# A change to a kernel

A Trainium2 kernel in raw Bass. Each change is traced through the code before it is run; then its result is given, and at the end why.

## The inputs

From the reference program:

~~~python
kernel_name = 'mk_adj_ffn_d1_adj_r2_4898e6'
~~~

The reference program's inputs, by name, type and shape:

~~~text
x: float32 [2048, 256]
adj: float32 [2048, 2048]
L0_gnn_W: float32 [512, 256]
L0_gnn_a_w: float32 [256]
L0_gnn_a_b: float32 []
L0_gnn_fc_w: float32 [256, 256]
L0_gnn_fc_b: float32 [256]
L0_ffn_Wg: float32 [256, 8]
L0_ffn_bg: float32 [8]
L0_ffn_W1: float32 [8, 256, 1024]
L0_ffn_b1: float32 [8, 1024]
L0_ffn_W2: float32 [8, 1024, 256]
L0_ffn_b2: float32 [8, 256]
~~~

## The kernel

This version passes the check below. Parts that the changes do not touch are left out, as marked.

~~~python
from contextlib import ExitStack
import concourse.bass as bass
from concourse import mybir
F32 = mybir.dt.float32
F32R = mybir.dt.float32r
I32 = mybir.dt.int32
ALU = mybir.AluOpType
ACT = mybir.ActivationFunctionType
AXIS = mybir.AxisListType.X
P = 128
SLOPE = 0.2
MASKED = -9000000000000000.0
LN_EPS = 1e-05
GATE_EPS = 0.01
BANK = 512
def graph_attention_experts(nc, x, adj, gnn_w, a_w, a_b, fc_w, fc_b, gate_w, gate_b, w1, b1, w2, b2, out):
    N, D = x.shape
    E, _, FF = w1.shape
    T = N // P
    DB = D // P
    FB = FF // P
    QUADS = N // BANK
    JQ = BANK // P
    TOPK = 2
    PAIRS = TOPK * N
    TILE = 2 * P
    PAIR_TILES = (PAIRS - E) // TILE + E
    SLOTS = 2 * PAIR_TILES
    TE = T * E
# ... lines 30 to 35 stand in the diff
    with ctx:
        def sb(name, shape, dt=F32):
            return ctx.enter_context(nc.sbuf_tensor(name, shape, dt))
        def sem(name):
            return ctx.enter_context(nc.semaphore(name))
        ident = sb("ident", [P, P])
        ones = sb("ones", [P, P])
        below = sb("below", [P, P])
        same_expert = sb("same_expert", [P, E])
# ... lines 45 to 50 stand in the diff
        stats = sb("stats", [P, T, 6])
        moments = sb("moments", [P, T, 2])
# ... lines 53 to 59 stand in the diff
        e_max = sb("e_max", [P, 2])
        neg_max = sb("neg_max", [P, 2])
        half_sums = sb("half_sums", [P, T, 2])
        row_sum = sb("row_sum", [P, T])
        row_rcp = sb("row_rcp", [P, T])
        ab_col = sb("ab_col", [P, 1])
        gate_ws = sb("gate_ws", [P, DB, E])
        gate_bs = sb("gate_bs", [P, E])
        b1_cols = sb("b1_cols", [P, E * FB])
        b2_parts = sb("b2_parts", [B2K, D], F32R)
# ... lines 70 to 72 left out
        tile_expert = sb("tile_expert", [1, PAIR_TILES], I32)
# ... lines 74 to 79 left out
        def at(name, offset, shape, dt=F32):
            return nc.alloc_sbuf_tensor_at(name, shape, dt, offset=base + offset)
        K = 1024
        w1_sb = at("w1_sb", 0, [P, E, DB, FF])
        LOW = E * DB * FF * 4
        w2_sb = at("w2_sb", LOW, [P, E, FB, D])
        A = LOW + E * FB * D * 4
        B, C, X, Z = A + 16 * K, A + 32 * K, A + 48 * K, A + 64 * K
        v_hi = at("v_hi", LOW, [P, T, D], F32R)
        v_lo = at("v_lo", LOW + 16 * K, [P, T, D], F32R)
        s2_rows = at("s2_rows", LOW + 32 * K, [P, N])
        adj_sb = at("adj_sb", LOW + 40 * K, [P, 2, N])
        relu_part = at("relu_part", LOW + 56 * K, [P, N])
        z = at("z", A, [P, 2, N])
        probs = at("probs", B, [P, 2, N])
# ... lines 95 to 122 stand in the diff
        gates2 = routing("gates2", [P, T, E])
        first = routing("first", [P, T, E])
# ... lines 125 to 133 left out
        top_w = routing("top_w", [P, TOPK, T])
# ... lines 135 to 141 left out
        part = routing("part", [P, 2, TOPK, T])
        ended = routing("ended", [P, PAIR_TILES, E - 1])
        ended_sum = routing("ended_sum", [P, PAIR_TILES])
# ... lines 145 to 147 left out
        in_row = at("in_row", B, [P, TOPK * T, P])
        in_slot = at("in_slot", Z, [P, TOPK * T, SLOTS])
        slot_vals = at("slot_vals", A, [P, TOPK * T, 2, SLOTS])
# ... lines 151 to 154 left out
        w1_hi = at("w1_hi", C, [P, DB, FF], F32R)
        w1_lo = at("w1_lo", C + 8 * K, [P, DB, FF], F32R)
        xt_hi = at("xt_hi", X, [P, 2, DB, TILE], F32R)
        xt_lo = at("xt_lo", X + 4 * K, [P, 2, DB, TILE], F32R)
        h_full = at("h_full", X + 8 * K, [P, 2, BANK])
# ... lines 160 to 180 stand in the diff
        attn_psum = sem("attn_psum"); rcp_ready = sem("rcp_ready"); x1_ready = sem("x1_ready")
# ... lines 182 to 191 stand in the diff
        w1_hi_ready = sem("w1_hi_ready"); w1_lo_ready = sem("w1_lo_ready")
        w2_hi_ready = sem("w2_hi_ready"); w2_lo_ready = sem("w2_lo_ready")
        h_psum = sem("h_psum"); h_full_ready = sem("h_full_ready")
        h_hi_ready = sem("h_hi_ready"); h_lo_ready = sem("h_lo_ready"); h_used = sem("h_used")
        y_ready = sem("y_ready")
        adj_tiles = adj.rearrange("(t p) j -> p t j", p=P)
        x_tiles = x.rearrange("(t p) d -> p t d", p=P)
        out_tiles = out.rearrange("(t p) d -> p t d", p=P)
        xn2_tiles = xn2_dram.rearrange("(t p) d -> p t d", p=P)
# ... lines 201 to 207 stand in the diff
        block = ctx.enter_context(nc.Block())
        @block.sync
# ... lines 210 to 221 stand in the diff
            sp.wait_ge(b2_zero, 1)
            sp.dma_start(b2_rows[0:E, :], b2).then_inc(late_in, 16)
            sp.dma_start(b2_rows[32:B2K, :], b2).then_inc(late_in, 16)
            sp.dma_start(gate_ws[:, :, :], gate_w.rearrange("(b p) e -> p b e", p=P)).then_inc(late_in, 16)
            sp.dma_start(gate_bs[:, :], gate_b.unsqueeze(0).to_broadcast([P, E])).then_inc(late_in, 16)
# ... lines 227 to 235 left out
            for half in range(DB):
                sp.dma_start(w1_sb[:, E - 1, half, :], w1_view[:, E - 1, half, :]).then_inc(w1_in, 16)
            for g in range(XG):
                ts = slice(g * T // XG, (g + 1) * T // XG)
                sp.wait_ge(x1_ready, (g + 1) * T // XG)
                sp.dma_start(out_tiles[:, ts, :], x_sb[:, ts, :]).then_inc(out_init, 16)
# ... lines 242 to 253 stand in the diff
        def _(pool):
            steps = [0]
            def after(instruction):
                instruction.then_inc(pool_step, 1)
                steps[0] += 1
# ... lines 259 to 264 stand in the diff
                               pattern=[[-1, P]], channel_multiplier=1).then_inc(consts, 1)
            pool.affine_select(out=below[:, :], in_=ones[:, :], compare_op=ALU.is_gt, fill=0.0, base=0,
# ... lines 267 to 298 left out
            with pool.Fori(1, T // 2) as k:
                for par in range(2):
                    total(2 * k + par - 2)
# ... lines 302 to 307 stand in the diff
                pool.tensor_copy(gather_now[:, par, :], gather_idx[:, bass.ds(2 * t, 2)]).then_inc(gather_cols, 1)
                pool.wait_ge(xn2_out, 16 * XG)
# ... lines 310 to 346 left out
        def evict_turned(eng, stage, unit, copy, done, dst):
            g, b = unit // DB, unit % DB
            eng.wait_ge(xt_turned, stage * DB * QUADS + unit + 1)
            copy(dst[:, b, g * BANK:(g + 1) * BANK], turn_bank[unit % 4][:, :]).then_inc(done, 1)
        @block.scalar
# ... lines 352 to 360 stand in the diff
                               scale=(1 - SLOPE) / SLOPE, bias=s1_pos[:, bass.ds(t, 1)]).then_inc(relu_ready, 1)
            def relu(t, par, half):
                cols = slice(half * N // 2, (half + 1) * N // 2)
                act.activation(relu_part[:, cols], z[:, par, cols], ACT.Relu, scale=(1 - SLOPE) / SLOPE,
                               bias=s1_pos[:, bass.ds(t, 1)]).then_inc(relu_ready, 1)
            def exponent(t, par, half):
                cols = slice(half * N // 2, (half + 1) * N // 2)
                act.wait_ge(e_ready, 2 * t + half + 1)
                if half == 0:
                    act.wait_ge(neg_max_ready, t + 1)
                if not isinstance(t, int) or t > 1:
                    act.wait_ge(turned, 4 * t + 2 * half - 6)
                act.activation(probs[:, par, cols], z[:, par, cols], ACT.Exp, bias=neg_max[:, par:par + 1],
                               accum_out=half_sums[:, bass.ds(t, 1), half]).then_inc(probs_ready, 1)
            def round_turned(t, q):
                act.wait_ge(turned, 4 * t + q + 1)
                copy(pt_hi[:, q, :], turn_bank[q][:, :]).then_inc(pt_hi_ready, 1)
            def attention(t, par):
                static = isinstance(t, int)
                here = not static or t >= 0
                following = not static or t + 1 < T
                ahead = not static or t + 2 < T
                if following:
                    exponent(t + 1, 1 - par, 0)
                if here:
                    round_turned(t, 2)
                if ahead:
                    relu_row(t + 2, par)
                    relu(t + 2, par, 0)
                if here:
                    round_turned(t, 3)
                if following:
                    exponent(t + 1, 1 - par, 1)
                if following:
                    round_turned(t + 1, 0)
                if ahead:
# ... lines 397 to 433 stand in the diff
            def expert_of(t):
                return act.value_load(tile_expert[0:1, bass.ds(t, 1)], min_val=0, max_val=E - 1)
            def round_w1(t, c, e):
                cols = slice(c * FF // 2, (c + 1) * FF // 2)
# ... lines 438 to 502 left out
        def _(vec):
            steps = [0]
            def after(instruction):
# ... lines 506 to 531 stand in the diff
                vec.tensor_tensor_reduce(products[:, b, :], gnn_ws[:, b, :], aw_rows[:, :], 1.0, 0.0,
                                         ALU.mult, ALU.add, dst).then_inc(proj_step, 1)
            vec.wait_ge(proj_step, 2 * DB)
            vec.wait_ge(consts, CONSTS)
# ... lines 536 to 565 stand in the diff
                    .then_inc(mask_ready, 1)
            def masked(t):
                vec.wait_ge(mask_ready, t + 1)
                if not isinstance(t, int) or t > 1:
                    vec.wait_ge(probs_ready, 2 * t - 2)
            def spread_s2(t, par):
                vec.tensor_tensor_reduce(z[:, par, :], adj_sb[:, par, :], s2_rows[:, :], 1.0, -3.0e38,
                                         ALU.add, ALU.max, z_max[:, par:par + 1]).then_inc(z_ready, 1)
            def rest_turned(t, q):
                vec.wait_ge(pt_hi_ready, 4 * t + q + 1)
                vec.tensor_tensor(pt_lo[:, q, :], turn_bank[q][:, :], pt_hi[:, q, :].bitcast(F32), ALU.subtract)\
                    .then_inc(pt_lo_ready, 1)
            def finish_rows(t, par):
                vec.wait_ge(sum_ready, t + 1)
                vec.reciprocal(row_rcp[:, bass.ds(t, 1)], row_sum[:, bass.ds(t, 1)]).then_inc(rcp_ready, 1)
                vec.wait_ge(attn_psum, t + 1)
                vec.wait_ge(rcp_ready, t + 1)
                vec.scalar_tensor_tensor(x_sb[:, bass.ds(t, 1), :], attn_bank[par][:, 0:D].unsqueeze(1),
                                         row_rcp[:, bass.ds(t, 1)], x_sb[:, bass.ds(t, 1), :],
                                         ALU.mult, ALU.add).then_inc(x1_ready, 1)
            def attention(t, par, half):
# ... lines 587 to 593 stand in the diff
                    finish_rows(t - 1, 1 - par)
# ... lines 595 to 600 stand in the diff
                    rest_turned(t + 1, 0)
                if ahead:
# ... lines 603 to 627 stand in the diff
            after(vec.tensor_reduce(norm[:, :], logits[:, :, :], AXIS, ALU.max))
            vec.tensor_tensor(logits[:, :, :], logits[:, :, :], grid(norm[:, :], 2), ALU.subtract)\
# ... lines 630 to 667 left out
                                    ALU.logical_shift_right))
            after(vec.tensor_copy(part[:, :, :, :], part_int[:, :, :, :]))
# ... lines 670 to 694 stand in the diff
            after(vec.tensor_scalar(gather_f[:, :], slot_token[:, :], -1.0, 0.0, ALU.add, ALU.max))
            vec.tensor_copy(gather_idx[:, :], gather_f[:, :]).then_inc(tables, 1)
# ... lines 697 to 710 stand in the diff
                vec.tensor_tensor(w2_lo[:, rows, :].unsqueeze(1), w2_sb[:, bass.ds(e, 1), rows, :],
                                  w2_hi[:, rows, :].bitcast(F32).unsqueeze(1), ALU.subtract).then_inc(w2_lo_ready, 1)
            def rest_x(t, par):
                vec.wait_ge(x_hi_ready, t + 1)
                vec.tensor_tensor(xt_lo[:, par, :, :], xt_bank[par][:, :].rearrange("p (b n) -> p b n", b=DB),
                                  xt_hi[:, par, :, :].bitcast(F32), ALU.subtract).then_inc(x_lo_ready, 1)
# ... lines 717 to 731 left out
            def step(t, par):
                static = isinstance(t, int)
                if not static or 0 <= t < PAIR_TILES:
                    select_bias(t)
                    e = expert_of(t)
                    rest_w2(t, 0, e)
# ... lines 738 to 750 stand in the diff
                    split_hidden(t + 1, 2)
                    split_hidden(t + 1, 3)
# ... lines 753 to 756 left out
                    step(2 * k + par, par)
            for t in range(2 * (PAIR_TILES // 2 - 1), PAIR_TILES):
# ... lines 759 to 793 stand in the diff
                if not isinstance(t, int) or t > 0:
                    pe.wait_ge(pt_lo_ready, 4 * t + q - 3)
                for j in range(JQ):
                    c = (JQ * q + j) * P
                    mm = pe.transpose(turn_bank[q][:, j * P:(j + 1) * P], probs[:, par, c:c + P], ident[:, :])
                mm.then_inc(turned, 1)
            def attend(t, par, q):
# ... lines 801 to 803 left out
                for j in range(JQ):
# ... lines 805 to 807 left out
                    for n, (left, right) in enumerate(passes):
                        mm = pe.matmul(attn_bank[par][:, 0:D], left[:, q, cols], right[:, block_j, :],
                                       start=(block_j == 0 and n == 0), stop=(block_j == T - 1 and n == 2))
                if q == QUADS - 1:
                    mm.then_inc(attn_psum, 1)
            def attention(t, par):
                for q in range(QUADS):
# ... lines 815 to 823 stand in the diff
                for par in range(2):
# ... lines 825 to 838 stand in the diff
            hot = chosen[:, :, :].rearrange("p t e -> p (t e)")
            pe.matmul(wide_bank[0][:, 0:P], hot, ones[:, :], start=True, stop=True).then_inc(totals_psum, 1)
            pe.matmul(attn_bank[1][:, 0:TE], below[:, :], hot, start=True, stop=False)
            pe.wait_ge(totals_ready, 1)
            pe.matmul(attn_bank[1][:, 0:TE], totals[:, :], earlier[:, :, :].rearrange("p t e -> p (t e)"),
# ... lines 844 to 851 stand in the diff
            mm.then_inc(slots_psum, 1)
            def turn_x(t, par, half):
                pe.wait_ge(rows_in[par], 32 * half + 32)
# ... lines 855 to 921 left out
        args.append(nc.dram_tensor(name, a.shape, mybir.dt.from_np(a.dtype), kind="ExternalInput").ap())
    shape = arrays["x"].shape
# ... lines 924 to 926 left out
~~~

## The check

Each version is built for the chip and then run in the instruction-level simulator with its race detector on. The run must end, and the outputs must be finite and agree with the reference within bounds. A version can fail by a data race, a semaphore race, a deadlock, NaN or inf, wrong values, a read of memory that it has not written, or a refusal by the build. The simulator fills memory that was never written with NaN and refuses most reads of bytes that still belong to an earlier tile.

## Change 1, to the kernel above

~~~diff
--- before.py
+++ after.py
@@ -30,6 +30,9 @@
     NO_TOKEN = 2.0 * N
     HBANKS = FB // 2
     B2K = 32 + E
+    FCK = 33
+    EARLY_ROWS, LATE_ROWS = slice(0, T - 2), slice(T - 2, T)
+    HOTS = 4
     CONSTS = 8
     assert D == 256 and N == 2048 and FB == 8 and TE == P
     ctx = ExitStack()
@@ -45,6 +48,7 @@
         earlier = sb("earlier", [P, T, E])
         column = sb("column", [P, P])
         minus_one = sb("minus_one", [P, 1])
+        table_scratch = sb("table_scratch", [P, 1])
         token = sb("token", [P, T])
         expert_id = sb("expert_id", [P, E])
         tile_limits = sb("tile_limits", [P, E])
@@ -53,7 +57,7 @@
         spread = sb("spread", [P, T])
         rstd = sb("rstd", [P, T])
         newton = sb("newton", [P, T])
-        s1 = sb("s1", [P, T])
+        centre = sb("centre", [P, T])
         s1_pos = sb("s1_pos", [P, T])
         z_max = sb("z_max", [P, 2])
         relu_max = sb("relu_max", [P, 2])
@@ -95,28 +99,38 @@
         pt_hi = at("pt_hi", C, [P, QUADS, BANK], F32R)
         pt_lo = at("pt_lo", C + 8 * K, [P, QUADS, BANK], F32R)
         x_sb = at("x_sb", X, [P, T, D])
-        fc_ext = at("fc_ext", A, [P, DB, D + 1])
-        gnn_ws = at("gnn_ws", A + 3 * K, [P, 2 * DB, D])
-        aw_rows = at("aw_rows", A + 7 * K, [P, D])
-        fcb_rows = at("fcb_rows", A + 8 * K, [P, D])
-        c2_cols = at("c2_cols", A + 9 * K, [P, DB])
-        c2_wide = at("c2_wide", A + 10 * K, [P, DB, P])
-        products = at("products", A + 11 * K, [P, 2 * DB, D])
-        v_full = at("v_full", Z, [P, 2, D])
+        xn_t = at("xn_t", 32 * K, [P, DB, N])
+        early = [48 * K]
+        def spare(name, shape, dt=F32):
+            size = 4
+            for n in shape[1:]:
+                size *= n
+            offset = early[0]
+            early[0] = offset + (size + 31) // 32 * 32
+            assert early[0] <= LOW
+            return at(name, offset, shape, dt)
+        fc_ext = spare("fc_ext", [P, DB, D + 1])
+        gnn_ws = spare("gnn_ws", [P, 2 * DB, D])
+        aw_rows = spare("aw_rows", [P, D])
+        products = spare("products", [P, 2 * DB, D])
+        c2_cols = spare("c2_cols", [P, DB])
+        c2_wide = spare("c2_wide", [P, DB, P])
+        fcb_raw = spare("fcb_raw", [FCK, D])
+        fcb_parts = spare("fcb_parts", [FCK, D], F32R)
+        ones_r = spare("ones_r", [FCK, P], F32R)
         b2_rows = at("b2_rows", Z + 3 * K, [B2K, D])
         b1_raw = at("b1_raw", Z + 2 * K, [E * FB, P])
         xn = at("xn", B, [P, T, D])
-        xn_t = at("xn_t", C, [P, DB, N])
         xn2 = at("xn2", A, [P, T, D])
         xn2_t = at("xn2_t", B, [P, DB, N])
-        rt = [C]
+        rt = [X]
         def routing(name, shape, dt=F32):
             size = 4
             for n in shape[1:]:
                 size *= n
             offset = rt[0]
             rt[0] = offset + (size + 31) // 32 * 32
-            assert rt[0] <= X
+            assert rt[0] <= Z
             return at(name, offset, shape, dt)
         logits = routing("logits", [P, T, E])
         gates = routing("gates", [P, T, E])
@@ -160,21 +174,22 @@
         y_sb = at("y_sb", X + 12 * K, [P, 2, 2, D])
         x_rows = at("x_rows", Z, [P, 2, 2, D])
         bank = [ctx.enter_context(nc.psum_tensor(f"bank{i}", [P, BANK], F32)) for i in range(8)]
-        turn_bank, attn_bank, wide_bank = bank[0:4], bank[4:6], bank[6:8]
+        turn_bank, attn_bank, wide_bank, value_bank = bank[0:4], bank[4:6], bank[6:8], bank[4:8]
         h_bank, y_bank, xt_bank = bank[0:4], bank[4:6], bank[6:8]
         xn2_dram = nc.dram_tensor("xn2_dram", [N, D], F32).ap()
-        x_in = sem("x_in"); small_in = sem("small_in"); late_in = sem("late_in")
+        x_in = [sem(f"x_in{g}") for g in range(4)]; small_in = sem("small_in"); late_in = sem("late_in")
         adj_in = [sem("adj_in0"), sem("adj_in1")]
         w1_in = sem("w1_in"); w2_in = sem("w2_in"); xn2_out = sem("xn2_out"); out_init = sem("out_init")
         rows_in = [sem("rows_in0"), sem("rows_in1")]; added = sem("added")
         consts = sem("consts"); pool_step = sem("pool_step")
         proj_step = sem("proj_step"); c_ready = sem("c_ready")
-        ln_var = sem("ln_var"); ln_std = sem("ln_std"); ln_step = sem("ln_step"); ln_done = sem("ln_done"); xn_ready = sem("xn_ready")
+        ln_var = sem("ln_var"); ln_std = sem("ln_std"); ln_step = sem("ln_step"); ln_done = sem("ln_done"); xn_odd = sem("xn_odd"); xn_even = sem("xn_even"); centre_ready = sem("centre_ready")
         xt_turned = sem("xt_turned"); xt_even = sem("xt_even"); xt_odd = sem("xt_odd")
         s2_psum = sem("s2_psum"); s2_ready = sem("s2_ready")
-        v_psum = sem("v_psum"); v_added = sem("v_added"); v_hi_ready = sem("v_hi_ready"); v_ready = sem("v_ready")
+        bias_zero = sem("bias_zero"); bias_hi = sem("bias_hi"); bias_ready = sem("bias_ready")
+        v_psum = sem("v_psum"); v_hi_ready = sem("v_hi_ready"); v_ready = sem("v_ready")
         b1_turned = sem("b1_turned"); b1_ready = sem("b1_ready")
-        s1_ready = sem("s1_ready"); s1_raw = sem("s1_raw")
+        s1_ready = sem("s1_ready"); preloaded = sem("preloaded")
         mask_ready = sem("mask_ready"); z_ready = sem("z_ready"); relu_ready = sem("relu_ready")
         e_max_ready = sem("e_max_ready"); e_ready = sem("e_ready"); probs_ready = sem("probs_ready"); sum_ready = sem("sum_ready")
         turned = sem("turned"); pt_hi_ready = sem("pt_hi_ready"); pt_lo_ready = sem("pt_lo_ready")
@@ -182,10 +197,10 @@
         logits_psum = sem("logits_psum"); route = sem("route"); exp_ready = sem("exp_ready")
         logits_shifted = sem("logits_shifted"); weights_ready = sem("weights_ready")
         chosen_ready = sem("chosen_ready"); totals_psum = sem("totals_psum"); totals_ready = sem("totals_ready")
-        position_psum = sem("position_psum"); onehots = sem("onehots"); slots_psum = sem("slots_psum")
+        position_psum = sem("position_psum"); slots_hot = sem("slots_hot"); rows_hot = sem("rows_hot"); pos_ready = sem("pos_ready"); vals_ready = sem("vals_ready"); slots_psum = sem("slots_psum")
         neg_max_ready = sem("neg_max_ready"); b2_zero = sem("b2_zero"); b2_hi = sem("b2_hi"); b2_lo = sem("b2_lo")
         b2_selected = sem("b2_selected"); routed_b1 = sem("routed_b1")
-        tables = sem("tables"); experts_known = sem("experts_known"); xn2_ready = sem("xn2_ready")
+        tables = sem("tables"); experts_known = sem("experts_known"); one_rows = sem("one_rows")
         pool_passed = sem("pool_passed")
         gather_cols = sem("gather_cols"); add_cols = sem("add_cols")
         xt_psum = sem("xt_psum"); x_hi_ready = sem("x_hi_ready"); x_lo_ready = sem("x_lo_ready")
@@ -201,7 +216,7 @@
         w1_view = w1.rearrange("e (b p) f -> p e b f", p=P)
         w2_view = w2.rearrange("e (b p) d -> p e b d", p=P)
         XG = 4
-        SMALL = 5
+        SMALL = 6
         LATE = 5
         def per_expert(ap, n=T):
             return ap.unsqueeze(2).to_broadcast([P, n, E])
@@ -210,12 +225,14 @@
         def _(sp):
             for g in range(XG):
                 ts = slice(g * T // XG, (g + 1) * T // XG)
-                sp.dma_start(x_sb[:, ts, :], x_tiles[:, ts, :]).then_inc(x_in, 16)
+                sp.dma_start(x_sb[:, ts, :], x_tiles[:, ts, :]).then_inc(x_in[g], 16)
             sp.dma_start(gnn_ws[:, :, :], gnn_w.rearrange("(b p) f -> p b f", p=P)).then_inc(small_in, 16)
             sp.dma_start(aw_rows[:, :], a_w.unsqueeze(0).to_broadcast([P, D])).then_inc(small_in, 16)
-            sp.dma_start(fcb_rows[:, :], fc_b.unsqueeze(0).to_broadcast([P, D])).then_inc(small_in, 16)
             sp.dma_start(fc_ext[:, :, 0:D], fc_w.rearrange("(b p) f -> p b f", p=P)).then_inc(small_in, 16)
             sp.dma_start(ab_col[:, :], a_b.unsqueeze(0).to_broadcast([P, 1])).then_inc(small_in, 16)
+            sp.wait_ge(bias_zero, 1)
+            sp.dma_start(fcb_raw[0:1, :], fc_b.unsqueeze(0)).then_inc(small_in, 16)
+            sp.dma_start(fcb_raw[32:33, :], fc_b.unsqueeze(0)).then_inc(small_in, 16)
             for t in range(2):
                 sp.dma_start(adj_sb[:, t, :], adj_tiles[:, t, :]).then_inc(adj_in[t], 16)
             sp.dma_start(b1_raw[:, :], b1.rearrange("e (b p) -> (e b) p", p=P)).then_inc(late_in, 16)
@@ -242,12 +259,13 @@
             sp.wait_ge(attn_psum, T)
             sp.wait_ge(e_ready, 2 * T)
             sp.wait_ge(z_ready, T)
+            for g in range(XG):
+                ts = slice(g * T // XG, (g + 1) * T // XG)
+                sp.wait_ge(xn_even, T // 2 + 2 * g + 2)
+                sp.wait_ge(xn_odd, T // 2 + 2 * g + 2)
+                sp.dma_start(xn2_tiles[:, ts, :], xn2[:, ts, :]).then_inc(xn2_out, 16)
             for e in range(E):
                 sp.dma_start(w2_sb[:, e, :, :], w2_view[:, e, :, :]).then_inc(w2_in, 16)
-            for g in range(XG):
-                ts = slice(g * T // XG, (g + 1) * T // XG)
-                sp.wait_ge(xn2_ready, (g + 1) * T // XG)
-                sp.dma_start(xn2_tiles[:, ts, :], xn2[:, ts, :]).then_inc(xn2_out, 16)
             sp.wait_ge(out_init, 16 * XG)
             sp.wait_ge(added, 32 * PAIR_TILES)
         @block.gpsimd
@@ -259,6 +277,7 @@
                 pool.wait_ge(pool_step, steps[0])
             pool.memset(ident[:, :], 0.0).then_inc(pool_step, 1)
             pool.memset(ones[:, :], 1.0).then_inc(pool_step, 1)
+            pool.memset(fcb_raw[:, :], 0.0).then_inc(bias_zero, 1)
             pool.wait_ge(pool_step, 2)
             steps[0] = 2
             pool.affine_select(out=ident[:, :], in_=ident[:, :], compare_op=ALU.not_equal, fill=1.0, base=0,
@@ -302,6 +321,18 @@
                     leaky(2 * k + par, par)
             total(T - 2)
             total(T - 1)
+            kt = TOPK * T
+            top_w_pairs = top_w[:, :, :].rearrange("p k t -> p (k t)").unsqueeze(2).to_broadcast([P, kt, SLOTS])
+            pool.wait_ge(xn2_out, 16 * XG)
+            for g in range(HOTS):
+                ks = slice(g * kt // HOTS, (g + 1) * kt // HOTS)
+                ts = slice(g * kt // HOTS % T, g * kt // HOTS % T + kt // HOTS)
+                pool.wait_ge(slots_hot, g + 1)
+                pool.tensor_tensor(slot_vals[:, ks, 0, :], in_slot[:, ks, :],
+                                   token[:, ts].unsqueeze(2).to_broadcast([P, kt // HOTS, SLOTS]), ALU.mult)\
+                    .then_inc(vals_ready, 1)
+                pool.tensor_tensor(slot_vals[:, ks, 1, :], in_slot[:, ks, :], top_w_pairs[:, ks, :], ALU.mult)\
+                    .then_inc(vals_ready, 1)
             pool.wait_ge(tables, 3)
             pool.wait_ge(slots_psum, 1)
             def gather(t, par):
@@ -352,9 +383,16 @@
         def _(act):
             def copy(dst, src):
                 return act.activation(dst, src, ACT.Copy)
-            def square_root(stage):
-                act.wait_ge(ln_var, stage + 1)
-                act.activation(spread[:, :], newton[:, :], ACT.Sqrt).then_inc(ln_std, 1)
+            def square_root(n, ts):
+                act.wait_ge(ln_var, n)
+                act.activation(spread[:, ts], newton[:, ts], ACT.Sqrt).then_inc(ln_std, 1)
+            def preload(func, n):
+                act.wait_ge(preloaded, n)
+                act.activation(table_scratch[:, :], minus_one[:, :] if func == ACT.Exp else ones[:, 0:1], func)\
+                    .then_inc(preloaded, 1)
+            def normalise(t, dst, done):
+                act.activation(dst[:, t, :], x_sb[:, t, :], ACT.Identity, scale=rstd[:, t:t + 1],
+                               bias=centre[:, t:t + 1]).then_inc(done, 1)
             def relu_row(t, par):
                 act.wait_ge(z_ready, t + 1)
                 act.activation(relu_max[:, par:par + 1], z_max[:, par:par + 1], ACT.Relu,
@@ -397,37 +435,70 @@
                     relu(t + 2, par, 1)
                 if following:
                     round_turned(t + 1, 1)
-            square_root(0)
+            square_root(1, slice(0, T))
+            act.wait_ge(centre_ready, 1)
+            for t in range(1, T, 2):
+                normalise(t, xn, xn_odd)
             for unit in range(0, DB * QUADS, 2):
                 evict_turned(act, 0, unit, copy, xt_even, xn_t)
+            preload(ACT.Exp, 0)
             for c in range(QUADS):
                 act.wait_ge(s2_psum, c + 1)
                 act.activation(s2_rows[:, c * BANK:(c + 1) * BANK], wide_bank[c % 2][:, :], ACT.Copy, scale=SLOPE)\
                     .then_inc(s2_ready, 1)
-            for t in range(T):
-                act.wait_ge(v_added, 2 * t + 2)
-                copy(v_hi[:, t, :], v_full[:, t % 2, :]).then_inc(v_hi_ready, 1)
+            def round_value(t):
+                act.wait_ge(v_psum, t + 1)
+                copy(v_hi[:, t, :], value_bank[t % 4][:, 0:D]).then_inc(v_hi_ready, 1)
+            for t in range(0, 2):
+                round_value(t)
             act.wait_ge(s1_ready, 1)
             relu_row(0, 0)
-            for half in range(2):
-                relu(0, 0, half)
-            for t in range(-1, 2):
+            relu(0, 0, 0)
+            for t in range(2, 4):
+                round_value(t)
+            relu(0, 0, 1)
+            for t in range(4, 8):
+                round_value(t)
+            exponent(0, 0, 0)
+            act.wait_ge(s1_ready, 2)
+            relu_row(1, 1)
+            relu(1, 1, 0)
+            for t in range(8, 10):
+                round_value(t)
+            exponent(0, 0, 1)
+            for t in range(10, 13):
+                round_value(t)
+            round_turned(0, 0)
+            for t in range(13, T):
+                round_value(t)
+            relu(1, 1, 1)
+            round_turned(0, 1)
+            act.wait_ge(s1_ready, T)
+            for t in range(0, 2):
                 attention(t, t % 2)
             with act.Fori(1, T // 2 - 2) as k:
                 for par in range(2):
                     attention(2 * k + par, par)
-            for t in range(T - 4, T):
+            for t in range(T - 4, T - 1):
                 attention(t, t % 2)
-            square_root(1)
-            for unit in range(0, DB * QUADS, 2):
+            square_root(2, EARLY_ROWS)
+            attention(T - 1, 1)
+            act.wait_ge(centre_ready, 2)
+            for t in range(1, T - 2, 2):
+                normalise(t, xn2, xn_odd)
+            square_root(3, LATE_ROWS)
+            evict_turned(act, 1, 0, copy, xt_even, xn2_t)
+            act.wait_ge(centre_ready, 3)
+            normalise(T - 1, xn2, xn_odd)
+            for unit in range(2, DB * QUADS, 2):
                 evict_turned(act, 1, unit, copy, xt_even, xn2_t)
+            preload(ACT.Exp, 1)
             act.wait_ge(logits_shifted, 1)
             act.activation(gates2[:, :, :], logits[:, :, :], ACT.Exp).then_inc(exp_ready, 1)
             act.wait_ge(totals_psum, 1)
             copy(totals[:, :], wide_bank[0][:, 0:P]).then_inc(totals_ready, 1)
             act.wait_ge(b1_turned, 1)
             copy(b1_cols[:, :], wide_bank[1][:, 0:E * FB]).then_inc(b1_ready, 1)
-            act.wait_ge(tables, 3)
             act.wait_ge(experts_known, 1)
             act.wait_ge(w1_in, 16 * DB * E)
             act.wait_ge(b1_ready, 1)
@@ -506,26 +577,34 @@
                 instruction.then_inc(route, 1)
                 steps[0] += 1
                 vec.wait_ge(route, steps[0])
-            def layer_norm(stage, dst):
-                for t in range(T):
-                    if stage == 0 and t % (T // XG) == 0:
-                        vec.wait_ge(x_in, 16 * XG)
-                    vec.bn_stats(stats[:, t, :], x_sb[:, t, :]).then_inc(ln_step, 1)
-                for t in range(T):
+            def row_moments(stage, ts):
+                for t in range(T)[ts]:
                     vec.wait_ge(ln_step, stage * T + t + 1)
-                    bn = vec.bn_aggr(moments[:, t, :], stats[:, t, :])
-                    bn.then_inc(ln_done, 1)
-                vec.wait_ge(ln_done, (stage + 1) * T)
-                vec.tensor_scalar(newton[:, :], moments[:, :, 1], LN_EPS, None, ALU.add).then_inc(ln_var, 1)
-                vec.wait_ge(ln_std, stage + 1)
-                after(vec.reciprocal(rstd[:, :], spread[:, :]))
-                after(vec.tensor_tensor(spread[:, :], rstd[:, :], rstd[:, :], ALU.mult))
-                after(vec.tensor_tensor(spread[:, :], spread[:, :], newton[:, :], ALU.mult))
-                after(vec.tensor_scalar(spread[:, :], spread[:, :], -0.5, 1.5, ALU.mult, ALU.add))
-                after(vec.tensor_tensor(rstd[:, :], rstd[:, :], spread[:, :], ALU.mult))
-                for t in range(T):
-                    vec.tensor_scalar(dst[:, t, :], x_sb[:, t, :], moments[:, t, 0:1], rstd[:, t:t + 1],
-                                      ALU.subtract, ALU.mult).then_inc(xn2_ready if stage else xn_ready, 1)
+                    vec.bn_aggr(moments[:, t, :], stats[:, t, :]).then_inc(ln_done, 1)
+                vec.wait_ge(ln_done, stage * T + ts.stop)
+                vec.tensor_scalar(newton[:, ts], moments[:, ts, 1], LN_EPS, None, ALU.add).then_inc(ln_var, 1)
+            def inverse_root(n, ts):
+                vec.wait_ge(ln_std, n)
+                after(vec.reciprocal(rstd[:, ts], spread[:, ts]))
+                after(vec.tensor_tensor(spread[:, ts], rstd[:, ts], rstd[:, ts], ALU.mult))
+                after(vec.tensor_tensor(spread[:, ts], spread[:, ts], newton[:, ts], ALU.mult))
+                after(vec.tensor_scalar(spread[:, ts], spread[:, ts], -0.5, 1.5, ALU.mult, ALU.add))
+                after(vec.tensor_tensor(rstd[:, ts], rstd[:, ts], spread[:, ts], ALU.mult))
+                vec.scalar_tensor_tensor(centre[:, ts], moments[:, ts, 0], -1.0, rstd[:, ts], ALU.mult, ALU.mult)\
+                    .then_inc(centre_ready, 1)
+            def normalise(t, dst):
+                vec.tensor_scalar(dst[:, t, :], x_sb[:, t, :], moments[:, t, 0:1], rstd[:, t:t + 1],
+                                  ALU.subtract, ALU.mult).then_inc(xn_even, 1)
+            def statistics(t):
+                vec.bn_stats(stats[:, bass.ds(t, 1), :], x_sb[:, bass.ds(t, 1), :]).then_inc(ln_step, 1)
+            for g in range(XG):
+                vec.wait_ge(x_in[g], 16)
+                for t in range(g * T // XG, (g + 1) * T // XG):
+                    statistics(t)
+            row_moments(0, slice(0, T))
+            inverse_root(1, slice(0, T))
+            for t in range(0, T, 2):
+                normalise(t, xn)
             vec.wait_ge(small_in, 16 * SMALL)
             for b in range(2 * DB):
                 dst = fc_ext[:, b, D:D + 1] if b < DB else c2_cols[:, b - DB:b - DB + 1]
@@ -536,30 +615,13 @@
             for b in range(DB):
                 vec.tensor_scalar(c2_wide[:, b, :], ones[:, :], c2_cols[:, b:b + 1], None, ALU.mult)\
                     .then_inc(c_ready, 1)
-            after(vec.tensor_reduce(same_expert[:, :], ident[:, :].rearrange("p (t e) -> p e t", e=E), AXIS, ALU.add))
-            after(vec.tensor_tensor(earlier[:, :, :], below[:, :].rearrange("p (t e) -> p t e", e=E),
-                                    same_expert[:, :].unsqueeze(1).to_broadcast([P, T, E]), ALU.mult))
-            layer_norm(0, xn)
             for unit in range(1, DB * QUADS, 2):
                 evict_turned(vec, 0, unit, vec.tensor_copy, xt_odd, xn_t)
-            for t in range(T):
-                vec.wait_ge(v_psum, t + 1)
-                if t >= 2:
-                    vec.wait_ge(v_ready, t - 1)
-                vec.tensor_tensor(v_full[:, t % 2, :], attn_bank[t % 2][:, 0:D], fcb_rows[:, :], ALU.add)\
-                    .then_inc(v_added, 1)
-                vec.tensor_tensor(s1[:, t:t + 1], attn_bank[t % 2][:, D:D + 1], ab_col[:, :], ALU.add)\
-                    .then_inc(v_added, 1)
-                vec.wait_ge(v_hi_ready, t + 1)
-                vec.tensor_tensor(v_lo[:, t, :], v_full[:, t % 2, :], v_hi[:, t, :].bitcast(F32), ALU.subtract)\
-                    .then_inc(v_ready, 1)
-            vec.wait_ge(v_added, 2 * T)
-            vec.tensor_scalar(s1_pos[:, :], s1[:, :], 1 - SLOPE, None, ALU.mult).then_inc(s1_ready, 1)
-            vec.wait_ge(late_in, 16 * LATE)
-            vec.tensor_copy(b2_parts[:, :], b2_rows[:, :]).then_inc(b2_hi, 1)
-            vec.wait_ge(b2_hi, 1)
-            vec.tensor_tensor(b2_parts[32:B2K, :], b2_rows[32:B2K, :], b2_parts[32:B2K, :].bitcast(F32),
-                              ALU.subtract).then_inc(b2_lo, 1)
+            vec.tensor_copy(ones_r[:, :], ones[0:FCK, :]).then_inc(one_rows, 1)
+            vec.tensor_copy(fcb_parts[:, :], fcb_raw[:, :]).then_inc(bias_hi, 1)
+            vec.wait_ge(bias_hi, 1)
+            vec.tensor_tensor(fcb_parts[32:FCK, :], fcb_raw[32:FCK, :], fcb_parts[32:FCK, :].bitcast(F32),
+                              ALU.subtract).then_inc(bias_ready, 1)
             def mask(t, par, turn):
                 vec.wait_ge(adj_in[par], 16 * turn + 16)
                 vec.tensor_scalar(adj_sb[:, par, :], adj_sb[:, par, :], 0.0, MASKED, ALU.is_le, ALU.mult)\
@@ -587,7 +649,7 @@
                 static = isinstance(t, int)
                 here = not static or t >= 0
                 following = not static or t + 1 < T
-                ahead = not static or 3 <= t + 3 < T
+                ahead = not static or t + 3 < T
                 if here:
                     rest_turned(t, 2)
                 if not static or t > 0:
@@ -595,6 +657,9 @@
                 if ahead:
                     mask(t + 3, 1 - par, half + (3 + par) // 2)
                     masked(t + 3)
+                if not static or t > 0:
+                    vec.wait_ge(x1_ready, t)
+                    statistics(t - 1)
                 if here:
                     rest_turned(t, 3)
                 if following:
@@ -603,25 +668,58 @@
                     spread_s2(t + 3, 1 - par)
                 if following:
                     rest_turned(t + 1, 1)
+            def rest_value(t):
+                vec.wait_ge(v_hi_ready, t + 1)
+                vec.tensor_scalar(s1_pos[:, t:t + 1], value_bank[t % 4][:, D:D + 1], ab_col[:, :], 1 - SLOPE,
+                                  ALU.add, ALU.mult).then_inc(s1_ready, 1)
+                vec.tensor_tensor(v_lo[:, t, :], value_bank[t % 4][:, 0:D], v_hi[:, t, :].bitcast(F32),
+                                  ALU.subtract).then_inc(v_ready, 1)
+            for t in range(2):
+                mask(t, t, 0)
+            after(vec.tensor_reduce(same_expert[:, :], ident[:, :].rearrange("p (t e) -> p e t", e=E), AXIS, ALU.add))
+            after(vec.tensor_tensor(earlier[:, :, :], below[:, :].rearrange("p (t e) -> p t e", e=E),
+                                    same_expert[:, :].unsqueeze(1).to_broadcast([P, T, E]), ALU.mult))
+            vec.wait_ge(late_in, 16 * LATE)
+            vec.tensor_copy(b2_parts[:, :], b2_rows[:, :]).then_inc(b2_hi, 1)
+            vec.wait_ge(b2_hi, 1)
+            vec.tensor_tensor(b2_parts[32:B2K, :], b2_rows[32:B2K, :], b2_parts[32:B2K, :].bitcast(F32),
+                              ALU.subtract).then_inc(b2_lo, 1)
             vec.wait_ge(s2_ready, QUADS)
-            for t in range(3):
-                mask(t, t % 2, t // 2)
-                masked(t)
-                spread_s2(t, t % 2)
+            masked(0)
+            spread_s2(0, 0)
+            for t in range(0, 4):
+                rest_value(t)
+            spread_s2(1, 1)
+            for t in range(4, T):
+                rest_value(t)
             for t in range(-1, 2):
                 attention(t, t % 2, 0)
             with vec.Fori(1, T // 2 - 2) as k:
                 for par in range(2):
                     attention(2 * k + par, par, k)
-            for t in range(T - 4, T):
+            for t in range(T - 4, T - 1):
                 attention(t, t % 2, t // 2)
+            row_moments(1, EARLY_ROWS)
+            rest_turned(T - 1, 2)
+            inverse_root(2, EARLY_ROWS)
+            rest_turned(T - 1, 3)
+            finish_rows(T - 2, 0)
+            vec.wait_ge(probs_ready, 2 * T)
+            for t in range(0, T - 2, 2):
+                normalise(t, xn2)
+            vec.wait_ge(x1_ready, T - 1)
+            statistics(T - 2)
             finish_rows(T - 1, 1)
             vec.wait_ge(x1_ready, T)
-            layer_norm(1, xn2)
+            statistics(T - 1)
+            row_moments(1, LATE_ROWS)
+            inverse_root(3, LATE_ROWS)
+            normalise(T - 2, xn2)
             for unit in range(1, DB * QUADS, 2):
                 evict_turned(vec, 1, unit, vec.tensor_copy, xt_odd, xn2_t)
             def grid(ap, axis):
                 return ap.unsqueeze(axis).to_broadcast([P, T, E])
+            vec.wait_ge(out_init, 16 * XG)
             vec.wait_ge(logits_psum, 1)
             after(vec.tensor_tensor(logits[:, :, :], attn_bank[0][:, 0:TE].rearrange("p (t e) -> p t e", e=E),
                                     grid(gate_bs[:, :], 1), ALU.add))
@@ -670,25 +768,31 @@
             kt = TOPK * T
             def pairs(ap, n):
                 return ap.rearrange("p k t -> p (k t)").unsqueeze(2).to_broadcast([P, kt, n])
-            vec.wait_ge(xn2_out, 16 * XG)
-            vec.tensor_tensor(in_row[:, :, :], column[:, :].unsqueeze(1).to_broadcast([P, kt, P]),
-                              pairs(part[:, 0, :, :], P), ALU.is_equal).then_inc(onehots, 1)
-            after(vec.tensor_tensor(in_slot[:, :, :], column[:, 0:SLOTS].unsqueeze(1).to_broadcast([P, kt, SLOTS]),
-                                    pairs(part[:, 1, :, :], SLOTS), ALU.is_equal))
-            for k in range(TOPK):
-                vec.tensor_tensor(slot_vals[:, k * T:(k + 1) * T, 0, :], in_slot[:, k * T:(k + 1) * T, :],
-                                  token[:, :].unsqueeze(2).to_broadcast([P, T, SLOTS]), ALU.mult)\
-                    .then_inc(onehots, 1)
-            vec.tensor_tensor(slot_vals[:, :, 1, :], in_slot[:, :, :], pairs(top_w[:, :, :], SLOTS), ALU.mult)\
-                .then_inc(onehots, 1)
             after(vec.tensor_tensor(ended[:, :, :],
                                     tiles_end[:, 0:E - 1].unsqueeze(1).to_broadcast([P, PAIR_TILES, E - 1]),
                                     column[:, 0:PAIR_TILES].unsqueeze(2).to_broadcast([P, PAIR_TILES, E - 1]),
                                     ALU.is_le))
             after(vec.tensor_reduce(ended_sum[:, :], ended[:, :, :], AXIS, ALU.add))
+            vec.tensor_copy(tile_expert[:, :], ended_sum[0:1, :]).then_inc(experts_known, 1)
+            for g in range(HOTS):
+                ks = slice(g * kt // HOTS, (g + 1) * kt // HOTS)
+                vec.tensor_tensor(in_slot[:, ks, :], column[:, 0:SLOTS].unsqueeze(1).to_broadcast([P, kt // HOTS, SLOTS]),
+                                  pairs(part[:, 1, :, :], SLOTS)[:, ks, :], ALU.is_equal).then_inc(slots_hot, 1)
+                vec.tensor_tensor(in_row[:, ks, :], column[:, :].unsqueeze(1).to_broadcast([P, kt // HOTS, P]),
+                                  pairs(part[:, 0, :, :], P)[:, ks, :], ALU.is_equal).then_inc(rows_hot, 1)
             after(vec.tensor_scalar(row_expert[32:64, :], row_expert[32:64, :], -32.0, None, ALU.add))
             after(vec.tensor_scalar(b2_choice[:, :], ended_sum[0:B2K, :], row_expert[0:B2K, :], None, ALU.is_equal))
-            vec.tensor_copy(tile_expert[:, :], ended_sum[0:1, :]).then_inc(experts_known, 1)
+            vec.wait_ge(experts_known, 1)
+            def expert_of(t):
+                return vec.value_load(tile_expert[0:1, bass.ds(t, 1)], min_val=0, max_val=E - 1)
+            def rest_w1(t, c, e):
+                cols = slice(c * FF // 2, (c + 1) * FF // 2)
+                vec.wait_ge(w1_hi_ready, 2 * t + c + 1)
+                vec.tensor_tensor(w1_lo[:, :, cols].unsqueeze(1), w1_sb[:, bass.ds(e, 1), :, cols],
+                                  w1_hi[:, :, cols].bitcast(F32).unsqueeze(1), ALU.subtract).then_inc(w1_lo_ready, 1)
+            e_first = expert_of(0)
+            rest_w1(0, 0, e_first)
+            rest_w1(0, 1, e_first)
             vec.wait_ge(slots_psum, 1)
             after(vec.tensor_copy(slot_token[:, :], attn_bank[0][:, 0:SLOTS]))
             vec.tensor_copy(slot_weight[:, :], attn_bank[0][:, SLOTS:2 * SLOTS]).then_inc(tables, 1)
@@ -697,14 +801,6 @@
             after(vec.tensor_scalar(slot_empty[:, :], slot_token[:, :], 0.0, NO_TOKEN, ALU.is_equal, ALU.mult))
             vec.scalar_tensor_tensor(add_idx[:, :], slot_token[:, :], -1.0, slot_empty[:, :], ALU.add, ALU.add)\
                 .then_inc(tables, 1)
-            vec.wait_ge(experts_known, 1)
-            def expert_of(t):
-                return vec.value_load(tile_expert[0:1, bass.ds(t, 1)], min_val=0, max_val=E - 1)
-            def rest_w1(t, c, e):
-                cols = slice(c * FF // 2, (c + 1) * FF // 2)
-                vec.wait_ge(w1_hi_ready, 2 * t + c + 1)
-                vec.tensor_tensor(w1_lo[:, :, cols].unsqueeze(1), w1_sb[:, bass.ds(e, 1), :, cols],
-                                  w1_hi[:, :, cols].bitcast(F32).unsqueeze(1), ALU.subtract).then_inc(w1_lo_ready, 1)
             def rest_w2(t, c, e):
                 rows = slice(c * FB // 2, (c + 1) * FB // 2)
                 vec.wait_ge(w2_hi_ready, 2 * t + c + 1)
@@ -738,13 +834,15 @@
                     rest_w2(t, 1, e)
                 hidden = not static or 0 <= t + 1 < PAIR_TILES
                 ahead = not static or t + 2 < PAIR_TILES
-                e_ahead = expert_of(t + 2) if ahead else None
-                if ahead:
+                split_w1 = ahead and not (static and t == -2)
+                e_ahead = expert_of(t + 2) if split_w1 else None
+                if split_w1:
                     rest_w1(t + 2, 0, e_ahead)
                 if hidden:
                     split_hidden(t + 1, 0)
+                if split_w1:
+                    rest_w1(t + 2, 1, e_ahead)
                 if ahead:
-                    rest_w1(t + 2, 1, e_ahead)
                     rest_x(t + 2, par)
                 if hidden:
                     split_hidden(t + 1, 1)
@@ -759,35 +857,40 @@
                 step(t, t % 2)
         @block.tensor
         def _(pe):
-            def turn_rows(stage, src):
-                for unit in range(DB * QUADS):
-                    g, b = unit // DB, unit % DB
-                    pe.wait_ge(xn2_ready if stage else xn_ready, 4 * g + 4)
-                    if unit >= 4:
-                        pe.wait_ge(xt_odd if b else xt_even, stage * QUADS + unit // 2 - 1)
-                    for j in range(JQ):
-                        mm = pe.transpose(turn_bank[unit % 4][:, j * P:(j + 1) * P],
-                                          src[:, JQ * g + j, b * P:(b + 1) * P], ident[:, :])
-                    mm.then_inc(xt_turned, 1)
+            def turn_rows(stage, src, unit):
+                g, b = unit // DB, unit % DB
+                if b == 0:
+                    pe.wait_ge(xn_even, stage * T // 2 + 2 * g + 2)
+                    pe.wait_ge(xn_odd, stage * T // 2 + 2 * g + 2)
+                if unit >= 4:
+                    pe.wait_ge(xt_odd if b else xt_even, stage * QUADS + unit // 2 - 1)
+                for j in range(JQ):
+                    mm = pe.transpose(turn_bank[unit % 4][:, j * P:(j + 1) * P],
+                                      src[:, JQ * g + j, b * P:(b + 1) * P], ident[:, :])
+                mm.then_inc(xt_turned, 1)
             pe.wait_ge(consts, CONSTS)
-            turn_rows(0, xn)
-            pe.wait_ge(xt_even, QUADS)
-            pe.wait_ge(xt_odd, QUADS)
+            for unit in range(DB * QUADS):
+                turn_rows(0, xn, unit)
             pe.wait_ge(c_ready, DB)
             for c in range(QUADS):
+                pe.wait_ge(xt_even, c + 1)
+                pe.wait_ge(xt_odd, c + 1)
                 if c >= 2:
                     pe.wait_ge(s2_ready, c - 1)
                 for b in range(DB):
                     mm = pe.matmul(wide_bank[c % 2][:, :], c2_wide[:, b, :], xn_t[:, b, c * BANK:(c + 1) * BANK],
                                    start=(b == 0), stop=(b == DB - 1))
                 mm.then_inc(s2_psum, 1)
-            for t in range(T):
-                if t >= 2:
-                    pe.wait_ge(v_added, 2 * t - 2)
+            def value(t):
+                if 2 <= t < 4:
+                    pe.wait_ge(s2_ready, t + 1)
+                if t >= 4:
+                    pe.wait_ge(v_ready, t - 3)
                 for b in range(DB):
-                    mm = pe.matmul(attn_bank[t % 2][:, 0:D + 1], xn_t[:, b, t * P:(t + 1) * P], fc_ext[:, b, :],
-                                   start=(b == 0), stop=(b == DB - 1))
-                mm.then_inc(v_psum, 1)
+                    pe.matmul(value_bank[t % 4][:, 0:D + 1], xn_t[:, b, t * P:(t + 1) * P], fc_ext[:, b, :],
+                              start=(b == 0), stop=False)
+                pe.matmul(value_bank[t % 4][:, 0:D], ones_r[:, :], fcb_parts[:, :], start=False, stop=True)\
+                    .then_inc(v_psum, 1)
             def turn(t, par, q):
                 if q % 2 == 0:
                     pe.wait_ge(probs_ready, 2 * t + q // 2 + 1)
@@ -815,9 +918,15 @@
                     attend(t, par, q)
                     if not isinstance(t, int) or t + 1 < T:
                         turn(t + 1, 1 - par, q)
-            pe.wait_ge(v_ready, T)
+            pe.wait_ge(one_rows, 1)
+            pe.wait_ge(bias_ready, 1)
+            for t in range(T - 4):
+                value(t)
             for q in range(QUADS):
                 turn(0, 0, q)
+            for t in range(T - 4, T):
+                value(t)
+            pe.wait_ge(v_ready, T)
             for t in range(0, 2):
                 attention(t, t % 2)
             with pe.Fori(1, T // 2 - 2) as k:
@@ -825,14 +934,22 @@
                     attention(2 * k + par, par)
             for t in range(T - 4, T):
                 attention(t, t % 2)
-            turn_rows(1, xn2)
+            def gate(g):
+                pe.wait_ge(xt_even, QUADS + g + 1)
+                pe.wait_ge(xt_odd, QUADS + g + 1)
+                for t in range(JQ * g, JQ * g + JQ):
+                    for b in range(DB):
+                        mm = pe.matmul(attn_bank[0][:, t * E:(t + 1) * E], xn2_t[:, b, t * P:(t + 1) * P],
+                                       gate_ws[:, b, :], start=(b == 0), stop=(b == DB - 1))
+                return mm
             pe.wait_ge(late_in, 16 * LATE)
-            pe.wait_ge(xt_even, 2 * QUADS)
-            pe.wait_ge(xt_odd, 2 * QUADS)
-            for t in range(T):
+            pe.wait_ge(x1_ready, T - 1)
+            for g in range(QUADS):
                 for b in range(DB):
-                    mm = pe.matmul(attn_bank[0][:, t * E:(t + 1) * E], xn2_t[:, b, t * P:(t + 1) * P],
-                                   gate_ws[:, b, :], start=(b == 0), stop=(b == DB - 1))
+                    turn_rows(1, xn2, DB * g + b)
+                if g > 0:
+                    mm = gate(g - 1)
+            mm = gate(QUADS - 1)
             mm.then_inc(logits_psum, 1)
             pe.transpose(wide_bank[1][:, 0:E * FB], b1_raw[:, :], ident[0:E * FB, 0:E * FB]).then_inc(b1_turned, 1)
             pe.wait_ge(chosen_ready, 1)
@@ -844,8 +961,11 @@
                       start=False, stop=True)
             pe.matmul(attn_bank[1][:, TE:TE + E], totals[:, :], same_expert[:, :], start=True, stop=True)\
                 .then_inc(position_psum, 1)
-            pe.wait_ge(onehots, 4)
             for i in range(TOPK * T):
+                if i % (TOPK * T // HOTS) == 0:
+                    g = i // (TOPK * T // HOTS)
+                    pe.wait_ge(rows_hot, g + 1)
+                    pe.wait_ge(vals_ready, 2 * g + 2)
                 mm = pe.matmul(attn_bank[0][:, 0:2 * SLOTS], in_row[:, i, :],
                                slot_vals[:, i, :, :].rearrange("p v s -> p (v s)"),
                                start=(i == 0), stop=(i == TOPK * T - 1))
~~~

### Trace

1. The diff, hunk by hunk.
- Constants: FCK=33, EARLY/LATE_ROWS, HOTS=4.
- Buffers: `table_scratch` is added and `centre` replaces `s1`. `xn_t` moves to 32K and the early weights to 48K upward. `routing` moves from C to X.
- PSUM: `value_bank` = banks 4..7.
- Semaphores: `x_in` splits into four; `xn_odd`/`xn_even`, `slots_hot`, `rows_hot`, `vals_ready` and others are new.
- SP: `fcb_raw` loads are added, and the xn2 stores go before the w2 loads.
- Pool: memset of `fcb_raw`, and the `slot_vals` products.
- ACT: odd-row normalise, a hand-ordered prologue, early square roots.
- DVE: layer norm is split, statistics enter the attention loop, `ahead` loses its lower bound, the prologue masks two tiles instead of three, and the one-hots come in four groups.
- PE: `value` with a bias matmul, `turn_rows` per unit, `gate` per group.

2. Sizes. TE = P with N=2048 gives T=16 and E=8. LOW = 8·2·1024·4 = 64K. `xn_t` takes 2·2048·4 = 16K, so 32K..48K. The spare total is 2080+4096+1024+4096+32+1024+1024+1024+512 = 14912 bytes from 48K, under 64K. These bytes belong to experts 4..7 of `w1_sb`. The w1 loads for experts below E-1 are in lines left out, so their gating is not visible. The printed load is expert 7's only. No finding rests on this.

3. Bias matmul. Are rows 1..31 of `fcb_parts` written? `pool.memset(fcb_raw[:, :], 0.0)` comes first, SP waits `bias_zero` before its two row loads, and DVE copies all 33 rows after `small_in` ≥ 96. SMALL=6 matches gnn, aw, fc, ab and the two bias rows. The low part covers partition 32 only, and PE waits `bias_ready` and `one_rows`. The product is fcb_hi + fcb_lo on every row. It writes columns 0:D with start=False after a start=True group in that bank, so it accumulates.

4. Value banks. `value(2)` and `value(3)` wait `s2_ready` ≥ 3 and 4, which frees banks 6 and 7. `value(4)` waits `v_ready` ≥ 1. DVE reads a bank only after `v_hi_ready` t+1, so ACT's read of that tile is over, and `v_ready` follows both DVE reads of it. No bank is shared at one time.

5. Does the prologue start? DVE does mask(0), mask(1), waits `s2_ready` 4, `masked(0)`, `spread_s2(0, 0)` (z_ready=1), values 0..3, then `spread_s2(1, 1)` (z_ready=2), then values 4..15. ACT's round_value(0..1) needs only v_psum; relu_row(0) has z_ready 1; relu_row(1) waits z_ready 2, reachable after v_hi for 0..3. ACT has rounded tiles 2..7 before that. PE puts values 12..15 after `turn(0, 0, q)`; turn needs probs of tile 0, whose second half is issued by ACT after round_value(9). No cycle appears here.
`spread_s2(1, 1)` lacks `masked(1)`. VectorE is a strict FIFO, and later instructions between them (the `after` reductions, the b2 copy with its `b2_hi` wait) are waited for, so mask(1)'s result is old by then. Whether the detector accepts that implication remains a small risk.

6. DVE attention start. The old guard was `3 <= t + 3 < T`, false at t=-1; the new one is `t + 3 < T`, true at t=-1. The call is unchanged: `for t in range(-1, 2): attention(t, t % 2, 0)`. The body does `mask(t + 3, 1 - par, half + (3 + par) // 2)`.
- t=1: par=1, half=0, tile 4, slot 0, turn 0+2 = 2. Slot 0 holds tiles 0,2,4, so turn 2 is right.
- t=0: par=0, tile 3, slot 1, turn 0+1 = 1. Right.
- Middle, k=3, par=1: t=7, tile 10, slot 0, turn 3+2 = 5. Right.
- t=12, half=6: tile 15, slot 1, turn 7. Right.
- t=-1: par = -1 % 2 = 1, half=0, tile 2, slot 0, turn 0+2 = 2. Tile 2 is the second load of slot 0, so turn 1 was needed; -1 // 2 would have given it, but the call passes 0.

7. What does turn 2 demand? `vec.wait_ge(adj_in[par], 16 * turn + 16)` becomes `adj_in[0]` ≥ 48. Tile 0 gives 16, tile 2 gives 32, tile 4 gives 48. The old prologue called `mask(t, t % 2, t // 2)`, so tile 2 waited for 32, which fixes the meaning of the counts.
Can tile 4 be loaded before tile 2 is used? The refill loop is in lines left out. `adj_sb` has two slots and tile 4 lands on tile 2's bytes. In the passing version those bytes are masked and read by `spread_s2(2, 0)`, so the refill has to be ordered after that read, whose own increment is the third `z_ready`. In the new version `spread_s2(2, 0)` stands after mask(2) in the same in-order DVE queue. DVE waits for 48, SP waits for tile 2's spread, and neither moves. `adj_in[0]` stays at 32.

8. Does another path release it? `adj_in[0]` is raised only by adjacency loads. ACT's attention(0) then waits for z_ready 3 in relu_row(2), and PE stalls behind it. Nothing breaks the cycle.

9. Late part. Statistics in attention(1..14) cover rows 0..13, so `ln_step` reaches 30 when row_moments(1, EARLY_ROWS) asks for 30. xn2 overwrites z after `probs_ready` 32 on DVE and after ACT's own last Exp. Routing over `x_sb` is gated by `out_init` 64, and x1's readers end before `logits_psum`. `slot_vals` over xn2 waits `xn2_out` 64. `in_row` over `xn2_t` follows `logits_psum`. `w1_hi` at C no longer overlaps routing. These close.

10. Weighing. The wait for 48 at t=-1 holds on every schedule and comes in the first DVE attention call. The missing `masked(1)` is a weaker, earlier risk. The forecast is a hang: DVE stops at mask(2), waiting for a load of tile 4 that depends on tile 2 having been consumed.

Verdict before the run: it deadlocks (chance of passing: 4 in 100).

### Result

The version deadlocked.

~~~text
DeadlockException: Deadlock detected!
simulate(): machine quiescent with 39 timeline(s) still parked — deadlock:
  core 0 I-2098: parked on SemWait { wait: SyncWait { sync_type: semaphore, id: 106, ant_name: Some("adj_in0"), wait_mode: sem_ge_imm, wait_value: Some(48), wait_reg: None }, receive_overhead_ns: 7 }
  core 0 I-291: parked on SemWait { wait: SyncWait { sync_type: semaphore, id: 143, ant_name: Some("relu_ready"), wait_mode: sem_ge_reg, wait_value: None, wait_reg: Some("Pool_tmp_288") }, receive_overhead_ns: 35 }
  core 0 I-3301: parked on SemWait { wait: SyncWait { sync_type: semaphore, id: 150, ant_name: Some("pt_lo_ready"), wait_mode: sem_ge_imm, wait_value: Some(1), wait_reg: None }, receive_overhead_ns: 29 }
[cut]
~~~

## Trying a fix

Steps 6 and 7 found this fault: I-2098, parked on `adj_in0` for 48, is the wait of `mask(2)` at t=-1, where `half` is 0. The other printed waits, `relu_ready` and `pt_lo_ready`, are downstream. The call must pass `t // 2`, giving turn 1 and count 32.

~~~diff
--- before.py
+++ after.py
@@ -694,5 +694,5 @@
                 rest_value(t)
             for t in range(-1, 2):
-                attention(t, t % 2, 0)
+                attention(t, t % 2, t // 2)
             with vec.Fori(1, T // 2 - 2) as k:
                 for par in range(2):
~~~

At t=-1 the half is -1, so the turn is -1 + 2 = 1 and the wait is for 32, the second load of slot 0. For t=0 and t=1 the half stays 0, and the loop and tail already pass matching turns. `masked(2)` then needs `probs_ready` 2, which ACT's prologue supplies. The remaining risk is a hidden fault in the reordered late part or the absent `masked(1)`; no blocking order was found there. Chance of passing: 85 in 100.

The patched version passed the check.

The pass confirms that the count at t=-1 was the fault. It does not show that the absent `masked(1)` is safe beyond this check, and the patched version was not run on a chip. The patch cures the fault: it adds no wait, only lowers one count, and gives up nothing of the change. The formula in `attention` could be mended instead, but its other calls already pass the right half.

## Why change 1 failed

The rule that decides the case is that a wait must not ask for a load that depends on the waiter's own later work. It comes from the code's counts and the two slots of `adj_sb`; the refill's exact wait is left out, but in the hang no third load of slot 0 arrived, and lowering this one count made the run pass, so that load comes only after DVE has gone past this wait. That its wait is on tile 2's spread is inferred. Before the change, the guard `3 <= t + 3 < T` skipped t=-1 and the prologue masked tile 2 with `t // 2`.

A chip would hang too: the Trainium skill's page "Debugging Trainium Hangs" lists unsatisfiable semaphore waits as a cause (not run).

The trace in hindsight. The forecast was right. Step 6 decided it by evaluating the turn at t=-1, and step 7 turned that into a wait that cannot be met.

Step 8 is false where it says "PE stalls behind it", meaning ACT. The message shows a wait on `pt_lo_ready` for 1, and DVE's `rest_turned` raises that semaphore. The call for tile 0 stands after the blocked mask in `attention(-1)`, so PE likely stalls behind DVE directly.

Step 7's "SP waits for tile 2's spread" rested on left-out lines; the quiescent machine supports it.

The missing `masked(1)` of step 5 is also in the patched version, so it did not fail this check. That pass also supports step 9's late part as far as the simulator sees.

To carry over. When a guard change lets a branch run at an index that it skipped before, evaluate every turn or count argument at that index, a negative one included. Compare the awaited semaphore value with the loads that can land before that point.
